# A change to a kernel

A Trainium2 kernel in raw Bass. Each change is traced through the code before it is run; then its result is given, and at the end why.

## The inputs

The reference program's inputs, by name, type and shape:

~~~text
x: float32 [16, 512, 128]
adj: float32 [512, 512]
L0_gnn_alpha_train: float32 [512]
L0_gnn_w: float32 [128, 128]
L0_gnn_d: float32 [128]
L0_gnn_fc_in_w: float32 [128, 128]
L0_gnn_fc_in_b: float32 [128]
L1_gnn_W1: float32 [128, 128]
L1_gnn_b1: float32 [128]
L1_gnn_W2: float32 [128, 128]
L1_gnn_b2: float32 [128]
~~~

## The kernel

This version passes the check below. Parts that the changes do not touch are left out, as marked.

~~~python
import math
import numpy as np
import concourse.bass as bass
from concourse import mybir
from contextlib import ExitStack
F32 = mybir.dt.float32
ALU = mybir.AluOpType
ACT = mybir.ActivationFunctionType
AX = mybir.AxisListType
P = 128
N = 512
T = N // P
# ... lines 13 to 19 left out
PACKED = [b for b in LEVELS if b < P]
# ... lines 21 to 25 left out
BIG = 1024.0
CHAIN = 8
PANEL = 16
SPARK = 1e-16
# ... lines 30 to 36 stand in the diff
INV = 7
def shape_constants():
    p = np.arange(P)
# ... lines 40 to 63 left out
class Chain:
    def __init__(self, eng, sem):
        self.eng, self.sem, self.n = eng, sem, 0
# ... lines 67 to 74 left out
    def mark(self, ins):
        self.post(ins)
        return self.n
    def wait(self, number):
        self.eng.wait_ge(self.sem, number)
# ... lines 80 to 86 left out
def wide(ap, n):
    return ap.unsqueeze(2).broadcast_to([ap.shape[0], ap.shape[1], n])
def eig_gnn(nc, x, adj, alpha, w, d, fcw, fcb, W1, b1, W2, b2, consts, out, stop=99):
    ctx = ExitStack()
    with ctx:
        def sb(name, shape):
            return ctx.enter_context(nc.sbuf_tensor(name, shape, F32))
        def sem(name):
# ... lines 95 to 101 stand in the diff
        base4 = sb("base4", [P, 3 * len(LEVELS) + 1, T])
        own = sb("own", [P, len(PACKED) + 1, P])
        sib = sb("sib", [P, INV, P])
        upper = sb("upper", [P, P])
        lower = sb("lower", [P, P])
        before = sb("before", [P, T, N])
# ... lines 108 to 122 left out
        wTd = sb("wTd", [P, D])
        fcwT = sb("fcwT", [P, D])
        cI = sb("cI", [P, P])
# ... lines 126 to 132 stand in the diff
        m3 = UR[:, T * N:2 * T * N].rearrange("p (t n) -> p t n", t=T)
        pairs = UR[:, :].rearrange("p (t n s) -> p t n s", t=T, s=2)
        flat = UR[:, :].rearrange("p (t m) -> p t m", t=T)
# ... lines 136 to 138 left out
        am = sb("am", [P, N + 8])
        qrow = sb("qrow", [P, N])
        small = sb("small", [P, 64])
        eye = big[:, 4608:5120].rearrange("p (a b) -> p a b", a=2)
        Vt = big[:, 2048:4096].rearrange("p (t n) -> p t n", t=T)
        lam = sb("lam", [P, T])
        junk = big[:, 4096:4608]
        cw = sb("cw", [P, 40])
# ... lines 147 to 158 left out
        degrees_ready = sem("degrees_ready")
        degree_roots_ready = sem("degree_roots_ready")
        inverse_roots_ready = sem("inverse_roots_ready")
# ... lines 162 to 175 stand in the diff
        rq_ready = sem("rq_ready")
        ucn_ready = sem("ucn_ready")
        bq_ready = sem("bq_ready")
# ... lines 179 to 196 left out
        panel_ready = sem("panel_ready")
        panel_copied = sem("panel_copied")
# ... lines 199 to 214 left out
        householder_chain = sem("householder_chain")
# ... lines 216 to 296 left out
        rows = [hT[:, i * 540:i * 540 + N + 2] for i in range(15)]
# ... lines 298 to 317 left out
        def back_unit(u):
            grp, m = u // T, u % T
            return grp, m, slice(grp * N, (grp + 1) * N)
# ... lines 321 to 336 left out
        def window(b, j):
            wl = max(b, P)
            w0 = j * P // wl * wl
            return slice(w0, w0 + wl)
        NOTE = small[:, 23:24]
        S0, RN, Q, RQ, HK, RB, SG, GT, GZ, INVB, NINVB, U1, TMP, P0, BETAQ, RB0, HAL = (small[:, i:i + 1] for i in range(17))
        NA, CY = small[:, 44:49], small[:, 50:52]
        XN, N2, AL = (NA[:, i:i + 1] for i in (2, 3, 4))
        corr, y, z, ucN, tcol, y0, acorr, yq = (c4[:, i, :] for i in range(8))
# ... lines 346 to 359 stand in the diff
            return slice((k + 1) // P, T)
        def window_of(k):
            tp = (k + 1) // P
            return tp, T - tp, (k + 1) % P
        def panels():
            for kb in range(PANEL, N - 1, PANEL):
                tp, n_on, pp = window_of(kb)
# ... lines 367 to 373 stand in the diff
                first_pair[k], current[k] = kb, (i + 1) % 2
        panel_at = {kb: (i, tp, n_on) for i, (kb, tp, n_on) in enumerate(panels())}
        narrow_from = next(k for k in range(N) if window_of(k)[1] == 1)
        last_wide = max(kb for kb in panel_at if panel_at[kb][2] > 1)
        ready_number, copied_number, rest_number = {}, {}, {}
        for kb, (index, t0, n0) in panel_at.items():
# ... lines 380 to 395 stand in the diff
            if kb in panel_at and k - kb < steps_of(panel_at[kb][2]):
                return (kb, k - kb) + panel_at[kb]
            return None
        def column_of(k, tiles, s):
            return pairs[:, tiles, k, s]
# ... lines 401 to 418 left out
        Mrow, AH = before, notafter
# ... lines 420 to 430 left out
        def _(sp):
# ... lines 432 to 448 left out
            sp.dma_start(own[:, :, :], consts["c_own"].rearrange("p (a b) -> p a b", a=len(PACKED) + 1)).then_inc(masks_loaded, 16)
# ... lines 450 to 453 left out
            for dst, name in ((before[:, :, :], "c_before"), (notafter[:, :, :], "c_notafter")):
# ... lines 455 to 458 left out
            for u in range(GROUPS * T):
                grp, m, cols = back_unit(u)
                sp.wait_ge(result_ready, 4 * (u + 1))
                sp.dma_start(out[4 * grp:4 * grp + 4, m * P:(m + 1) * P, :].rearrange("b p d -> p b d"),
                             xs[:, m, cols].rearrange("p (b d) -> p b d", b=4)).then_inc(result_written, 16)
            sp.wait_ge(result_written, 16 * GROUPS * T)
        @block.tensor
        def _(pe):
# ... lines 467 to 486 left out
            def euler():
                n = 0
                tile = lambda m: slice(m * P, (m + 1) * P)
# ... lines 490 to 539 left out
                for at, mat, width, since in ((1, Mt, 1, 0), (2, M2t, 1, 0), (3, M3t, 3, 0), (6, M3t, 3, 3)):
                    pe.wait_ge(euler_stored, n)
                    for m in range(T):
                        for j in range(T):
                            last = nc.tensor.matmul(ps[6 + n % 2][:, m * width:(m + 1) * width], mat[:, j, tile(m)],
                                                    ones_chain[:, j, since:since + width], start=(j == 0), stop=(j == T - 1))
# ... lines 546 to 568 left out
                for grp in range(4):
                    cols = slice(grp * N, (grp + 1) * N)
# ... lines 571 to 592 left out
                    for third in (2, 1, 0):
                        for m in range(T):
                            pe.wait_ge(euler_stored, n if m == 0 else n - 1)
                            if third < 2:
                                for j in range(T):
                                    nc.tensor.matmul(ps[6 + n % 2][:, :], M3t[:, j, tile(m)], h[:, j, cols] if third else middle[:, j, :],
                                                     start=(j == 0), stop=False)
                                    yield
                            if third == 0:
                                nc.tensor.matmul(ps[6 + n % 2][:, :].rearrange("p (b d) -> p b d", b=4), ident[:, 0:P],
                                                 offset_field[:, m:m + 1, :].broadcast_to([P, 4, D]), start=False, stop=False)
                            for i in range(4):
                                for r in range(STEP3):
                                    last = nc.tensor.matmul(ps[6 + n % 2][:, tile(i)], Zt[r][i][:, tile(m)], terms[STEP3 * third + r],
                                                            start=(third == 2 and r == 0), stop=(r == STEP3 - 1 and (third == 2 or i == 3)))
# ... lines 608 to 612 left out
            def reflected_product(k):
                tp, n_on, pp = window_of(k)
# ... lines 615 to 617 left out
                else:
                    pe.wait_ge(zq_ready, k + 1)
                    nc.tensor.matmul(ps[4][:, 64:66], z[:, 0:1].broadcast_to([P, P]), flat[:, tp, 2 * k:2 * k + 4:3],
                                     start=True, stop=True).then_inc(s_ready, 1)
            def keep_clock(halves):
                for _ in range(halves):
                    nc.tensor.matmul(ps[1][:, 0:2 * P].rearrange("p (a d) -> p a d", a=2), ident[:, 0:P],
                                     ident[:, 0:P].unsqueeze(1).broadcast_to([P, 2, P]), start=True, stop=True)
            state = euler()
            adds_done = 0
            for k in range(N - 1):
                tp, n_on, pp = window_of(k)
                first, npend = first_pair[k], k - first_pair[k]
                final = k == N - 2
                x_of = lambda j: pairs[:, j, k, 1:2]
                one = ident[:, pp:pp + 1]
                over = lambda col: col.broadcast_to([P, P])
                switched = k and current[k] != current[k - 1]
                def pivot_row():
                    if npend:
                        pe.wait_ge(r_ready, k)
                        nc.tensor.matmul(ps[4][:, 0:2 * npend], over(one), flat[:, tp, 2 * first:2 * k],
# ... lines 640 to 649 stand in the diff
                pe.wait_ge(x_ready, k + 1)
                if k and k <= narrow_from:
                    pe.wait_ge(zq_ready, k)
                if k:
                    pe.wait_ge(u_ready, k)
                for j in range(tp, T):
                    last = nc.tensor.matmul(ps[2][:, 0:2 * npend + 3], over(x_of(j)), flat[:, j, 2 * first:2 * k + 3],
                                            start=(j == tp), stop=(j == T - 1))
                last.then_inc(dots_ready, 1)
# ... lines 659 to 670 stand in the diff
                    tile_product(T - 1).then_inc(products_ready, 1)
                else:
# ... lines 673 to 679 stand in the diff
                        nc.tensor.matmul(ps[3][:, 0:1], narrow_mats[current[k]], x_of(tp),
                                         start=True, stop=True).then_inc(y0_ready, 1)
                    pivot_row()
                for _ in range(euler_units(k)[1]):
                    next(state, None)
                keep_clock(halves_of[k][1])
                stage = panel_stage(k)
# ... lines 687 to 693 stand in the diff
                        pe.wait_ge(r_ready, k)
                        if copied_before[kb]:
                            pe.wait_ge(panel_copied, copied_before[kb])
                        for j in range(t0, T):
                            last = nc.tensor.transpose(ps[5][0:2 * PANEL, j * P:(j + 1) * P],
                                                       flat[:, j, 2 * (kb - PANEL):2 * kb], ident[:, 0:P])
                        last.then_inc(panel_ready, 1)
                    if step == 1:
                        pe.wait_ge(panel_copied, copied_number[kb, "rows", 0])
                        nc.tensor.matmul(ps[5][0:2 * PANEL, cols], swap[:, :], panel_rows[0][:, cols],
                                         start=True, stop=True).then_inc(panel_ready, 1)
                    if n0 > 1:
                        if 0 <= step - 2 < n0:
# ... lines 707 to 718 stand in the diff
                                         start=True, stop=True).then_inc(panel_ready, 1)
                        adds_done += 1
                if final:
# ... lines 722 to 725 left out
                else:
                    pe.wait_ge(y_done, k + 1)
                    nc.tensor.matmul(ps[3][:, 8:10], over(y[:, 0:1]), flat[:, tp, 2 * k + 1:2 * k + 3],
# ... lines 729 to 750 left out
            def reflector_products():
                one = ident[:, 0:P]
                pe.wait_ge(triangles_ready, 2 * T)
                for s in range(INV):
# ... lines 755 to 757 left out
                    for grp in range(T):
                        o = slice(grp * P, (grp + 1) * P)
# ... lines 760 to 764 left out
                    for grp in range(T):
                        o = slice(grp * P, (grp + 1) * P)
# ... lines 767 to 774 left out
                for grp in range(T):
                    mine = slice(grp * P, (grp + 1) * P)
# ... lines 777 to 795 left out
            def coupling_rows(li):
                b = LEVELS[li]
                pe.wait_ge(couplings_z_ready, li + 1)
                if b < P:
                    nw = T * b
                    nc.tensor.matmul(ps[0][:, 0:nw], own[:, li, :], own_rhs[:, 0:nw], start=True, stop=True)
                    nc.tensor.matmul(ps[1][:, 0:nw], own[:, li, :], own_rhs[:, nw:2 * nw],
# ... lines 803 to 807 left out
            for li, b in enumerate(LEVELS):
# ... lines 809 to 813 left out
                if packed:
                    for i, bank in enumerate((ps[0], ps[2], ps[3])):
                        pe.wait_ge(permutation_ready, 3 * li + i + 1)
                        nc.tensor.matmul(bank[:, 0:nw], own[:, li, :], own_rhs[:, i * nw:(i + 1) * nw],
# ... lines 818 to 867 left out
                if not final:
                    pe.wait_ge(basis_t_stored, li + 1)
                    if packed:
                        last = nc.tensor.matmul(ps[2][:, 0:nw], own[:, li, :], coupled_basis[:, 0:nw], start=True, stop=True)
                    else:
                        for w0, wl, js in windows(b):
                            win = slice(w0, w0 + wl)
# ... lines 875 to 896 left out
                for w0, wl, js in windows(b):
                    win = slice(w0, w0 + wl)
                    for j in js:
                        for i in js:
                            lhs, rhs = (m3, A) if final else (A, m3)
# ... lines 902 to 906 left out
            def back(u):
                grp, m, cols = back_unit(u)
# ... lines 909 to 912 left out
                for j in range(T):
                    last = nc.tensor.matmul(ps[6 + u % 2][:, :], A[:, j, m * P:(m + 1) * P], h[:, j, cols],
# ... lines 915 to 952 left out
        def _(pool):
            z = Chain(pool, pool_chain)
            z.post(nc.gpsimd.memset(UR[:, :], 0.0))
# ... lines 956 to 964 left out
                units = nc.gpsimd.tensor_copy(pairs[:, t, t * P:(t + 1) * P, 0], ident[:, 0:P])
            units.then_inc(pairs_zeroed, 1)
            ts(cI[:, :], ident[:, 0:P], (1.0 - DT) / DT, None, ALU.mult)
# ... lines 968 to 974 stand in the diff
                ts(dcol[:, :], dcol[:, :], 0.0, 1.0, ALU.max, ALU.min).then_inc(constants_ready, 1)
                pool.wait_ge(gate_ready, 1)
                yield
                for j in range(T):
                    mine = slice(j * P, (j + 1) * P)
# ... lines 980 to 996 left out
            for k in range(N - 1):
                pool.wait_ge(root_ready, 2 * k + 2)
                z(ts(SG, AL, 0.0, 0.5, ALU.is_ge, ALU.subtract))
                tt(HAL, AL, SG, ALU.mult).then_inc(signs_ready, 1)
                z(ts(GZ, XN, 0.0, 0.5, ALU.is_le, ALU.subtract))
                tt(P0, GZ, SG, ALU.mult).then_inc(signs_ready, 1)
                ts(GT, XN, 0.0, None, ALU.is_gt).then_inc(signs_ready, 1)
                if k < N - 2:
                    pool.wait_ge(beta_ready, k + 1)
                    pool.wait_ge(signs_ready, 3 * k + 3)
                    z(tt(U1, AL, erow[:, k:k + 1], ALU.subtract))
# ... lines 1008 to 1013 left out
                if k % PANEL == PANEL - 1:
# ... lines 1015 to 1018 left out
            four = lambda m: m.unsqueeze(1).broadcast_to([P, T, P])
# ... lines 1020 to 1038 left out
        def _(act):
# ... lines 1040 to 1072 left out
            def euler():
                n = 0
                tile = lambda m: slice(m * P, (m + 1) * P)
# ... lines 1076 to 1112 left out
                for at, width in ((1, 1), (2, 1), (3, 3), (6, 3)):
# ... lines 1114 to 1116 left out
                    nc.scalar.activation(ones_chain[:, :, at:at + width], ps[6 + n % 2][:, 0:T * width].rearrange("p (t v) -> p t v", t=T),
# ... lines 1118 to 1132 left out
                for grp in range(4):
                    cols = slice(grp * N, (grp + 1) * N)
# ... lines 1135 to 1142 left out
                    for third in (2, 1, 0):
                        for m in range(T):
                            for _ in range(3 if third == 2 else 7):
                                yield
                            act.wait_ge(euler_ready, n + 1)
                            nc.scalar.activation(middle[:, m, :] if third == 1 else h[:, m, cols], ps[6 + n % 2][:, :],
# ... lines 1149 to 1151 left out
            def pair_mask(k):
                tp, n_on, pp = window_of(k)
                if pp < P - 1:
                    nc.scalar.activation(pair_masks[:, tp, :], lower[:, pp:pp + 2][:, ::-1], ACT.Copy).then_inc(masks_ready, 1)
                else:
                    nc.scalar.activation(pair_masks[:, tp + 1, 0:1], lower[:, 0:1], ACT.Copy).then_inc(masks_ready, 1)
            def panel_copy(k, what):
                stage = panel_stage(k)
# ... lines 1160 to 1207 stand in the diff
                if npend:
# ... lines 1209 to 1215 stand in the diff
                    nc.scalar.activation(pairs[:, tp, N - 1, 0:1], ident[:, 0:1], ACT.Copy, scale=0.0).then_inc(unit_cleared, 1)
                if k and window_of(k - 1)[0] != tp:
                    nc.scalar.activation(pairs[:, tp - 1, k, 0:1], ident[:, 0:1], ACT.Copy, scale=0.0)
                if not final:
# ... lines 1220 to 1223 left out
                        nc.scalar.activation(yq[:, 0:1], y[:, 0:1], ACT.Copy, scale=RQ).then_inc(yq_ready, 1)
                    if n_on > 1:
                        special = 0 if after else 1
# ... lines 1227 to 1236 stand in the diff
                        if special + 1 < n_on:
                            more = n_on - special - 1
                            nc.scalar.activation(tcol2[:, special + 1:n_on, :], y[:, special + 1:n_on].unsqueeze(2).broadcast_to([P, more, 2]),
# ... lines 1240 to 1248 left out
                    nc.scalar.activation(pairs[:, tp, k, 0:1], ident[:, pp:pp + 1], ACT.Identity, scale=U1,
                                         bias=pairs[:, tp, k, 0:1]).then_inc(u_ready, 1)
# ... lines 1251 to 1300 left out
            for j in range(T):
                nc.scalar.activation(Vt[:, j, :].rearrange("p (a b) -> p a b", a=T),
                                     ones[:, :].unsqueeze(1).broadcast_to([P, T, P]), ACT.Copy, scale=0.0).then_inc(vt_zeroed, 1)
# ... lines 1304 to 1309 left out
            for li, b in enumerate(LEVELS):
                act.wait_ge(z_squares_ready, li + 1)
                used = slice(1, min(T * b, N) + 1)
                nc.scalar.activation(rows[9][:, used], rows[4][:, used], ACT.Sqrt).then_inc(z_roots_ready, 1)
# ... lines 1314 to 1337 left out
                for i in range(T):
                    win = window(b, i)
                    last = nc.scalar.activation(A[:, i, win], ps[4 + i][:, win], ACT.Copy)
# ... lines 1341 to 1348 left out
            def unit_squares(u):
                grp, m, cols = back_unit(u)
                act.wait_ge(means_ready, u + 1)
                for i in range(4):
                    mine = slice(m * C + grp * N + i * D, m * C + grp * N + (i + 1) * D)
# ... lines 1354 to 1358 left out
            for n in range(B + 2):
# ... lines 1360 to 1364 left out
                if 2 <= n < 2 + T:
                    i = n - 2
                    act.wait_ge(vectors_transposed, i + 1)
                    nc.scalar.activation(A[:, i, :], ps[6 + i % 2][:, :], ACT.Copy).then_inc(vectors_t_stored, 1)
# ... lines 1369 to 1377 left out
        def _(dve):
# ... lines 1379 to 1390 left out
            c(tt(dgv, rs, dg, ALU.subtract))
# ... lines 1392 to 1404 left out
            c.post(ts(dd, pos, 1.0, None, ALU.subtract))
            half = c4[:, 12, :]
            c(ts(half, dis, -0.5, None, ALU.mult))
            for m in range(T):
                dve.wait_ge(adj_transposed, m + 1)
                c.post(tt(whole[:, m, :], ps[1 + m][:, :], m1[:, m, :], ALU.add))
            c.sync()
            dve.wait_ge(inverse_roots_row_ready, 1)
            for j in range(T):
                c.post(stt(out=whole[:, j, :], in0=whole[:, j, :], scalar=half[:, j:j + 1],
                           in1=ps[0][:, :], op0=ALU.mult, op1=ALU.mult))
            c.sync()
            for j in range(T):
                stt(out=whole[:, j, j * P:(j + 1) * P], in0=ident[:, 0:P],
                    scalar=dd[:, j:j + 1], in1=whole[:, j, j * P:(j + 1) * P],
                    op0=ALU.mult, op1=ALU.add).then_inc(rest_ready, 1)
# ... lines 1421 to 1423 left out
            dve.wait_ge(rest_ready, T)
            h_.post(nc.vector.tensor_copy(small[:, 40:41], whole[:, 0, 0:1]))
            h_.post(nc.vector.tensor_copy(pairs[:, 1:T, 0, :], whole[:, 1:T, 0:1].broadcast_to([P, T - 1, 2])))
            h_.post(tt(pairs[:, 0, 0, 0:1], whole[:, 0, 0:1], lower[:, 1:2], ALU.mult))
            h_.post(stt(out=pairs[:, 0, 0, 1:2], in0=whole[:, 0, 0:1], scalar=lower[:, 0:1], in1=sparks[:, 1, 1:2],
# ... lines 1429 to 1446 stand in the diff
                return h_.mark(stt(out=space[:, 0:2 * npend].rearrange("p (l s) -> p l s", s=2),
                                   in0=pairs[:, T - 1, first:first + npend, :], scalar=1.0, in1=swapped,
                                   op0=ALU.mult, op1=ALU.mult, accum_out=out[:, 0:1]))
            def next_column(k):
                first, npend = first_pair[k], k - first_pair[k]
                dve.wait_ge(pivot_row_ready, k)
                h_.wait(narrow_sum(acorr, first, npend, ps[4], am[:, 216:432]))
                at = k + 1 - (T - 1) * P
                return tt(AH[:, T - 1:T, k], narrow_mats[current[k]][:, at:at + 1], acorr[:, 0:1], ALU.add)
            def next_reflected(k):
                tp, n_on, pp = window_of(k)
                on, here = slice(tp, T), slice(0, n_on)
                dve.wait_ge(yq_ready, k + 1)
                dve.wait_ge(bq_ready, k + 1)
                stt(out=z[:, 0:1] if n_on == 1 else column_of(k, on, 1), in0=AH[:, on, k], scalar=BETAQ, in1=yq[:, here],
                    op0=ALU.mult, op1=ALU.subtract).then_inc(zq_ready, 1)
            def reflected_dot(k):
                tp, n_on, pp = window_of(k)
                on = slice(tp, T)
                if n_on > 1:
                    dve.wait_ge(zq_ready, k + 1)
                    dve.wait_ge(u_ready, k + 1)
                    stt(out=am[:, 508:508 + n_on], in0=column_of(k, on, 1), scalar=1.0, in1=column_of(k, on, 0),
                        op0=ALU.mult, op1=ALU.mult, accum_out=SPART).then_inc(z_ready, 1)
            state = {"added": 0}
            def half_dot(k):
                dve.wait_ge(s_ready, k)
                return h_.mark(ts(HK, ps[4][:, 64:65], RQ, -0.5, ALU.mult, ALU.mult))
            def inverse_root(k):
                dve.wait_ge(root_ready, 2 * k + 1)
                return h_.mark(nc.vector.reciprocal(RB0, S0))
            def reflected_pair(k, npend, has_hk):
                tb, nb, _ = window_of(k - 1)
                h_.wait(has_hk)
                has_fix = h_.mark(stt(out=ps[2][:, 2 * npend - 1:2 * npend], in0=NA[:, 0:1], scalar=HK,
                                      in1=NA[:, 1:2] if nb > 1 else ps[4][:, 65:66], op0=ALU.mult, op1=ALU.add))
                stt(out=column_of(k - 1, slice(tb, T), 1), in0=column_of(k - 1, slice(tb, T), 0), scalar=HK,
                    in1=column_of(k - 1, slice(tb, T), 1) if nb > 1 else z[:, 0:1],
                    op0=ALU.mult, op1=ALU.add).then_inc(r_ready, 1)
                return has_fix
            def panel_rests(k):
                stage = panel_stage(k)
# ... lines 1489 to 1501 stand in the diff
                first, npend = first_pair[k], k - first_pair[k]
# ... lines 1503 to 1513 stand in the diff
                if k:
                    has_hk = half_dot(k)
                dve.wait_ge(root_ready, 2 * k + 2)
                if k:
                    has_fix = reflected_pair(k, npend, has_hk)
                h_.wait(inverse)
                has_rn = h_.mark(stt(out=RN, in0=N2, scalar=RB0, in1=S0, op0=ALU.mult, op1=ALU.add))
                if npend:
                    dve.wait_ge(r_ready, k)
                    h_.wait(has_fix)
                    has_products = products(on, n_on, first, npend, ps[2], am[:, 0:216])
                h_.wait(has_rn)
                has_rb = h_.mark(nc.vector.reciprocal(RB, RN))
                dve.wait_ge(signs_ready, 3 * k + 1)
                has_q = h_.mark(stt(out=Q, in0=RN, scalar=HAL, in1=N2, op0=ALU.mult, op1=ALU.add))
                h_.wait(has_rb)
                dve.wait_ge(signs_ready, 3 * k + 2)
                stt(out=INVB, in0=P0, scalar=8.0, in1=RB, op0=ALU.mult, op1=ALU.mult).then_inc(invb_ready, 1)
                if npend:
                    dve.wait_ge(pivot_row_ready, k)
                    has_column = products(on, n_on, first, npend, ps[4], am[:, 216:432])
                    h_.wait(has_products)
                panel_rests(k)
                dve.wait_ge(product_parts_ready, k + 1)
                summed(y[:, here], n_on, npend, am[:, 0:216]).then_inc(y_done, 1)
# ... lines 1539 to 1541 left out
                stt(out=am[:, 504:504 + n_on], in0=y[:, here], scalar=1.0, in1=x_now,
                    op0=ALU.mult, op1=ALU.mult, accum_out=CY[:, 0:1]).then_inc(y_ready, 1)
                h_.wait(has_q)
                nc.vector.reciprocal(RQ, Q).then_inc(rq_ready, 1)
                has_ninvb = h_.mark(stt(out=NINVB, in0=P0, scalar=-8.0, in1=RB, op0=ALU.mult, op1=ALU.mult))
# ... lines 1547 to 1549 left out
                stt(out=uc2[:, here, :], in0=pairs[:, on, k, 1:2].broadcast_to([P, n_on, 2]), scalar=RQ, in1=pair_masks[:, on, :],
                    op0=ALU.mult, op1=ALU.mult).then_inc(ucn_ready, 1)
                dve.wait_ge(column_parts_ready, k + 1)
                if npend:
                    h_.wait(has_column)
                h_.post(summed(AH[:, on, k], n_on, npend, am[:, 216:432]))
                dve.wait_ge(cy_ready, k + 1)
                h_.wait(has_ninvb)
                has_tmp = h_.mark(stt(out=TMP, in0=NINVB, scalar=ps[3][:, 8:9], in1=ps[3][:, 9:10], op0=ALU.mult, op1=ALU.add))
                h_.wait(has_tmp)
# ... lines 1560 to 1562 left out
                off = on_next.start - tp
                stt(out=pairs[:, on_next, k + 1, :], in0=uc2[:, off:n_on, :], scalar=TMP, in1=tcol2[:, off:n_on, :],
                    op0=ALU.mult, op1=ALU.add).then_inc(x_ready, 1)
            def narrow_column(k):
                tp, n_on, pp = window_of(k)
                first, npend = first_pair[k], k - first_pair[k]
                final = k == N - 2
                x_now = column_of(k, slice(tp, T), 1)
# ... lines 1571 to 1576 left out
                if stage and stage[1] == 3:
                    kb, step, index, t0, n0 = stage
                    dve.wait_ge(panel_ready, ready_number[kb, 2])
                    tt(narrow_mats[(index + 1) % 2], narrow_mats[index % 2], ps[5][:, (T - 1) * P:N], ALU.add).then_inc(panel_added, 1)
                    state["added"] += 1
                if current[k] != current[k - 1]:
# ... lines 1583 to 1586 left out
                has_fix = reflected_pair(k, npend, has_hk)
                h_.wait(inverse)
                has_rn = h_.mark(stt(out=RN, in0=N2, scalar=RB0, in1=S0, op0=ALU.mult, op1=ALU.add))
                if not final:
                    dve.wait_ge(r_ready, k)
                    h_.wait(has_fix)
                    has_corr = narrow_sum(corr, first, npend, ps[2], am[:, 0:216])
                h_.wait(has_rn)
                has_rb = h_.mark(nc.vector.reciprocal(RB, RN))
                dve.wait_ge(signs_ready, 3 * k + 1)
                has_q = h_.mark(stt(out=Q, in0=RN, scalar=HAL, in1=N2, op0=ALU.mult, op1=ALU.add))
                if not final:
                    h_.wait(has_corr)
# ... lines 1600 to 1602 left out
                h_.wait(has_rb)
                has_ninvb = h_.mark(stt(out=NINVB, in0=P0, scalar=-8.0, in1=RB, op0=ALU.mult, op1=ALU.mult))
# ... lines 1605 to 1607 left out
                h_.wait(has_q)
                nc.vector.reciprocal(RQ, Q).then_inc(rq_ready, 1)
                masks = lower[:, pp:pp + 2][:, ::-1]
                h_.wait(has_ninvb)
                has_mb = h_.mark(tt(MBS, masks, NINVB.broadcast_to([P, 2]), ALU.mult))
                dve.wait_ge(rq_ready, k + 1)
                dve.wait_ge(x_ready, k + 1)
                stt(out=ucN[:, 0:2], in0=x_now[:, 0:1].broadcast_to([P, 2]), scalar=RQ, in1=masks,
                    op0=ALU.mult, op1=ALU.mult).then_inc(ucn_ready, 1)
                h_.wait(has_mb)
# ... lines 1618 to 1621 left out
                h_.wait(has_ninvb)
                has_tmp = h_.mark(stt(out=TMP, in0=NINVB, scalar=ps[3][:, 8:9], in1=ps[3][:, 9:10], op0=ALU.mult, op1=ALU.add))
                h_.wait(has_tmp)
                dve.wait_ge(ucn_ready, k + 1)
                stt(out=pairs[:, tp, k + 1, :], in0=ucN[:, 0:2], scalar=TMP, in1=tcol[:, 0:2],
                    op0=ALU.mult, op1=ALU.subtract).then_inc(x_ready, 1)
# ... lines 1628 to 1653 left out
            for j in range(T):
                first = max(j * P, 1)
# ... lines 1656 to 1664 left out
            h_.wait(has_products)
# ... lines 1666 to 1673 left out
            h_.wait(has_diagonals)
# ... lines 1675 to 1777 left out
            for li, b in enumerate(LEVELS):
# ... lines 1779 to 2016 left out
                def secular(at, left, right_gap, keep_bounds):
# ... lines 2018 to 2034 left out
                    g.wait(has_sum1)
# ... lines 2036 to 2042 left out
                    g.wait(has_ends)
# ... lines 2044 to 2047 left out
                    g.wait(has_sum2)
# ... lines 2049 to 2055 left out
                    g.wait(has_left)
                    g.post(tt(H, to_left, bb, ALU.mult))
                    has_distances = g.mark(tt(x2, bb, x2, ALU.subtract))
                    g.wait(has_side)
# ... lines 2060 to 2062 left out
                    g.wait(has_distances)
# ... lines 2064 to 2067 left out
                    g.wait(has_sum3)
                    g.post(tt(sum3, H, sum3, ALU.mult))
                    g.wait(has_products)
# ... lines 2071 to 2168 left out
            def back_sums(u):
                grp, m, cols = back_unit(u)
# ... lines 2171 to 2182 left out
            def unit_result(u):
                grp, m, cols = back_unit(u)
# ... lines 2185 to 2197 left out
            for n in range(B + 2):
# ... lines 2199 to 2203 left out
                if 1 <= n <= B:
                    dve.wait_ge(mlp_ready, n)
                    tt(h[:, :, (n - 1) * D:n * D], ps[4 + (n + 1) % 2][:, :].rearrange("p (m d) -> p m d", m=T),
                       b2_r[:, :].unsqueeze(1).broadcast_to([P, T, D]), ALU.add).then_inc(mlp_stored, 1)
# ... lines 2208 to 2235 left out
~~~

## The check

Each version is built for the chip and then run in the instruction-level simulator with its race detector on. The run must end, and the outputs must be finite and agree with the reference within bounds. A version can fail by a data race, a semaphore race, a deadlock, NaN or inf, wrong values, a read of memory that it has not written, or a refusal by the build. The simulator fills memory that was never written with NaN and refuses most reads of bytes that still belong to an earlier tile.

## Change 1, to the kernel above

~~~diff
--- before.py
+++ after.py
@@ -30,7 +30,7 @@
 STEP3 = 3
 EULER_GROUPS = 127
 EULER_UNITS = 551
-PARTS = 3
+PARTS = 1
 NORMS_AT_ONCE = 2
 NEWTON = 5
 SAFE = 2.0 ** -12
@@ -95,7 +95,7 @@
             return ctx.enter_context(nc.semaphore(name))
         ps = [ctx.enter_context(nc.psum_tensor(f"ps{i}", [P, N], F32)) for i in range(8)]
         ident = sb("ident", [P, P + 1])
-        big = sb("big", [P, 2 * PARTS * T * N // 2])
+        big = sb("big", [P, 6144])
         iota = big[:, 5632:6144]
         G = sb("G", [P, STEPS, P])
         leafsel = big[:, 5120:5632]
@@ -126,7 +126,7 @@
         sparks = sb("sparks", [P, P, 2])
         swap = sb("swap", [2 * PANEL, 2 * PANEL])
         A = big[:, 0:2048].rearrange("p (t n) -> p t n", t=T)
-        whole = big[:, 3072:5120].rearrange("p (t n) -> p t n", t=T)
+        whole = A
         AsT = sb("AsT", [P, T, N])
         UR = sb("UR", [P, 2 * T * N])
         U = UR[:, 0:T * N].rearrange("p (t n) -> p t n", t=T)
@@ -162,14 +162,11 @@
         inverse_roots_row_ready = sem("inverse_roots_row_ready")
         pairs_zeroed = sem("pairs_zeroed")
         x_ready = sem("x_ready")
-        split_ready = sem("split_ready")
-        x_copied = sem("x_copied")
         column_parts_ready = sem("column_parts_ready")
         products_ready = sem("products_ready")
         product_parts_ready = sem("product_parts_ready")
         masks_ready = sem("masks_ready")
         rest_ready = sem("rest_ready")
-        part_stored = sem("part_stored")
         panel_rest = sem("panel_rest")
         root_ready = sem("root_ready")
         r_ready = sem("r_ready")
@@ -346,14 +343,8 @@
         MB, SPART, MBS = small[:, 32:33], small[:, 33:34], small[:, 34:36]
         scratch = [junk[:, :], eye[:, :, :].rearrange("p a b -> p (a b)"), leafsel[:, :], iota[:, :]]
         panel_rows = [junk_a[0:2 * PANEL, :], qrow[0:2 * PANEL, :]]
-        in_halves = big[:, :].bitcast(BF16).rearrange("p (b q t n) -> p b q t n", b=2, q=PARTS, t=T)
-        parts = [in_halves[:, i] for i in range(2)]
-        narrow_mats = [own[:, i, :] for i in range(2)]
-        own16 = own[:, 2, :].bitcast(BF16)
-        ident16 = own16[:, 0:P]
-        pairs16 = UR[:, :].bitcast(BF16).rearrange("p (t n s h) -> p t n s h", t=T, s=2, h=2)
-        xsp = cw[:, 0:12].rearrange("p (t c) -> p t c", c=3)
-        xsp16 = cw[:, 0:12].bitcast(BF16).rearrange("p (t c h) -> p t c h", c=3, h=2)
+        parts = [big[:, 2048 * i:2048 * (i + 1)].rearrange("p (t n) -> p t n", t=T) for i in range(2)]
+        narrow_mats = [m[:, T - 1, (T - 1) * P:N] for m in parts]
         pair_masks, uc2, tcol2 = (cw[:, 12 + 8 * i:20 + 8 * i].rearrange("p (t s) -> p t s", s=2) for i in range(3))
         banks = [ps[0], ps[1], ps[5]]
         def tiles_on(k):
@@ -367,7 +358,7 @@
                 if kb + steps_of(n_on) < N - 1:
                     yield kb, tp, n_on
         def steps_of(n_on):
-            return 5 + n_on if n_on > 1 else 4
+            return 3 + n_on if n_on > 1 else 4
         first_pair, current = [0] * N, [0] * N
         for i, (kb, tp, n_on) in enumerate(panels()):
             for k in range(kb + steps_of(n_on), N):
@@ -380,16 +371,10 @@
             for step in range(steps_of(n0)):
                 if step < 2 or step - 2 < n0:
                     ready_number[kb, step] = len(ready_number) + 1
-                if n0 > 1 and 0 <= step - 5 < n0:
-                    copied_number[kb, "second", step - 5] = len(copied_number) + 1
                 if step in (1, 2):
                     copied_number[kb, "rows", step - 1] = len(copied_number) + 1
                 if n0 > 1 and 0 <= step - 3 < n0:
-                    copied_number[kb, "first", step - 3] = len(copied_number) + 1
-                if n0 > 1 and 0 <= step - 5 < n0:
-                    rest_number[kb, "third", step - 5] = len(rest_number) + 1
-                if n0 > 1 and 0 <= step - 4 < n0:
-                    rest_number[kb, "second", step - 4] = len(rest_number) + 1
+                    rest_number[kb, step - 3] = len(rest_number) + 1
         copied_before = {kb: copied_number[kb, "rows", 0] - 1 for kb in panel_at}
         def panel_stage(k):
             kb = k - k % PANEL
@@ -640,10 +625,8 @@
                                          start=True, stop=True).then_inc(pivot_row_ready, 1)
                 def tile_product(m):
                     for j in range(tp, T):
-                        for q in range(PARTS):
-                            last = nc.tensor.matmul(ps[3][:, 16 + 3 * m:19 + 3 * m], parts[current[k]][:, q, j, m * P:(m + 1) * P],
-                                                    xsp16[:, j, :, 1], start=(j == tp and q == 0),
-                                                    stop=(j == T - 1 and q == PARTS - 1))
+                        last = nc.tensor.matmul(ps[3][:, 16 + m:17 + m], parts[current[k]][:, j, m * P:(m + 1) * P],
+                                                x_of(j), start=(j == tp), stop=(j == T - 1))
                     return last
                 if k == narrow_from:
                     reflected_product(k - 1)
@@ -659,12 +642,8 @@
                 if n_on > 1:
                     if k:
                         reflected_product(k - 1)
-                    pe.wait_ge(split_ready, k + 1)
-                    pe.wait_ge(x_copied, k + 1)
-                    if k == 0:
-                        pe.wait_ge(part_stored, PARTS * T)
                     if switched:
-                        pe.wait_ge(panel_rest, rest_number[first, "third", panel_at[first][2] - 1])
+                        pe.wait_ge(panel_rest, rest_number[first, panel_at[first][2] - 1])
                     for m in range(tp, T - 1):
                         tile_product(m)
                     pivot_row()
@@ -673,7 +652,7 @@
                     if k > narrow_from:
                         reflected_product(k - 1)
                     else:
-                        pe.wait_ge(panel_copied, copied_number[last_wide, "first", panel_at[last_wide][2] - 1])
+                        pe.wait_ge(panel_rest, rest_number[last_wide, panel_at[last_wide][2] - 1])
                     if not final:
                         if switched:
                             pe.wait_ge(panel_added, adds_done)
@@ -687,7 +666,6 @@
                 if stage:
                     kb, step, index, t0, n0 = stage
                     cols = slice(t0 * P, N)
-                    old, new = parts[index % 2], parts[(index + 1) % 2]
                     if step == 0:
                         if adds_done:
                             pe.wait_ge(panel_added, adds_done)
@@ -707,12 +685,9 @@
                             i = step - 2
                             pe.wait_ge(panel_copied, copied_number[kb, "rows", 1])
                             if i > 2:
-                                pe.wait_ge(panel_rest, rest_number[kb, "third", i - 3])
-                            for q in range(PARTS):
-                                nc.tensor.matmul(banks[i % 3][:, cols], ident16, old[:, q, t0 + i, cols],
-                                                 start=(q == 0), stop=False)
+                                pe.wait_ge(panel_rest, rest_number[kb, i - 3])
                             nc.tensor.matmul(banks[i % 3][:, cols], panel_rows[0][:, (t0 + i) * P:(t0 + i + 1) * P],
-                                             panel_rows[1][:, cols], start=False, stop=True).then_inc(panel_ready, 1)
+                                             panel_rows[1][:, cols], start=True, stop=True).then_inc(panel_ready, 1)
                     elif step == 2:
                         pe.wait_ge(panel_copied, copied_number[kb, "rows", 1])
                         nc.tensor.matmul(ps[5][:, cols], panel_rows[0][:, cols], panel_rows[1][:, cols],
@@ -968,7 +943,6 @@
             nc.gpsimd.tensor_copy(swap[:, :].rearrange("p (l s) -> p l s", s=2),
                                   ident[0:2 * PANEL, 0:2 * PANEL].rearrange("p (l s) -> p l s", s=2)[:, :, ::-1])
             nc.gpsimd.memset(cw[:, 12:20], 1.0)
-            nc.gpsimd.tensor_copy(ident16, ident[:, 0:P])
             ts(sparks[:, :, 1], ident[:, 0:P], SPARK, None, ALU.mult).then_inc(constants_ready, 1)
             def preparations():
                 pool.wait_ge(weights_loaded, 16 * 8)
@@ -1160,48 +1134,33 @@
                 if not stage:
                     return
                 kb, step, index, t0, n0 = stage
-                i = {"rows": step - 1, "first": step - 3, "second": step - 5}[what]
+                i = step - 1
                 if (kb, what, i) not in copied_number:
                     return
-                cols, new = slice(t0 * P, N), parts[(index + 1) % 2]
-                if what == "rows":
-                    act.wait_ge(panel_ready, ready_number[kb, i])
-                    nc.scalar.activation(panel_rows[i][:, cols], ps[5][0:2 * PANEL, cols], ACT.Copy).then_inc(panel_copied, 1)
-                    return
-                if what == "first":
-                    act.wait_ge(panel_ready, ready_number[kb, i + 2])
-                    if kb == last_wide and i == n0 - 1:
-                        nc.scalar.activation(narrow_mats[(index + 1) % 2], banks[i % 3][:, (T - 1) * P:N], ACT.Copy)
-                else:
-                    act.wait_ge(panel_rest, rest_number[kb, what, i])
-                nc.scalar.activation(new[:, 0 if what == "first" else 1, t0 + i, cols], banks[i % 3][:, cols],
-                                     ACT.Copy).then_inc(panel_copied, 1)
+                cols = slice(t0 * P, N)
+                act.wait_ge(panel_ready, ready_number[kb, i])
+                nc.scalar.activation(panel_rows[i][:, cols], ps[5][0:2 * PANEL, cols], ACT.Copy).then_inc(panel_copied, 1)
             state = euler()
             act.wait_ge(tables_loaded, 16 * 2)
             act.wait_ge(constants_ready, 1)
             pair_mask(0)
-            for q in range(PARTS):
-                for j in range(T):
-                    act.wait_ge(rest_ready, q * T + j + 1)
-                    nc.scalar.activation(parts[0][:, q, j, :], whole[:, j, :], ACT.Copy).then_inc(part_stored, 1)
-            act.wait_ge(part_stored, PARTS * T)
+            act.wait_ge(rest_ready, T)
             for k in range(N - 1):
                 tp, n_on, pp = window_of(k)
                 on, here = slice(tp, T), slice(0, n_on)
                 first, npend = first_pair[k], k - first_pair[k]
                 final = k == N - 2
-                width = 2 * npend + 3
+                width = 2 * npend + 1
                 if n_on > 1:
                     act.wait_ge(x_ready, k + 1)
-                    nc.scalar.activation(xsp[:, on, 0], column_of(k, on, 1), ACT.Copy).then_inc(x_copied, 1)
                 for _ in range(euler_units(k - 1)[2] if k else 0):
                     next(state, None)
                 panel_copy(k, "rows")
                 if n_on > 1:
                     if k and current[k] != current[k - 1]:
-                        act.wait_ge(panel_rest, rest_number[first, "third", panel_at[first][2] - 1])
+                        act.wait_ge(panel_rest, rest_number[first, panel_at[first][2] - 1])
                     nc.scalar.activation(am[:, 216:216 + n_on * width].rearrange("p (t l) -> p t l", t=n_on)[:, :, 2 * npend:width],
-                                         parts[current[k]][:, :, on, k + 1].rearrange("p q t -> p t q"),
+                                         parts[current[k]][:, on, k + 1:k + 2],
                                          ACT.Copy).then_inc(column_parts_ready, 1)
                 act.wait_ge(dots_ready, k + 1)
                 nc.scalar.activation(S0, ps[2][:, 2 * npend + 1:2 * npend + 2], ACT.Sqrt).then_inc(root_ready, 1)
@@ -1209,7 +1168,6 @@
                     nc.scalar.activation(NA, ps[2][:, 2 * npend - 2:2 * npend + 3], ACT.Copy).then_inc(root_ready, 1)
                 else:
                     nc.scalar.activation(NA[:, 2:5], ps[2][:, 0:3], ACT.Copy).then_inc(root_ready, 1)
-                panel_copy(k, "second")
                 if norms_at(k, 0):
                     next(norms)
                 if final:
@@ -1227,10 +1185,9 @@
                         act.wait_ge(invb_ready, k + 1)
                         act.wait_ge(masks_ready, k + 1)
                         nc.scalar.activation(MBS, pair_masks[:, tp + special, :], ACT.Copy, scale=INVB).then_inc(mb_ready, 1)
-                        panel_copy(k, "first")
                         act.wait_ge(products_ready, k + 1)
                         nc.scalar.activation(am[:, 0:n_on * width].rearrange("p (t l) -> p t l", t=n_on)[:, :, 2 * npend:width],
-                                             ps[3][:, 16 + 3 * tp:16 + 3 * T].rearrange("p (t q) -> p t q", q=3),
+                                             ps[3][:, 16 + tp:16 + T].unsqueeze(2),
                                              ACT.Copy).then_inc(product_parts_ready, 1)
                         act.wait_ge(y_done, k + 1)
                         act.wait_ge(mb_ready, k + 1)
@@ -1429,18 +1386,14 @@
                         op0=ALU.mult, op1=ALU.add))
             h_.sync()
             nc.vector.memset(NOTE, 0.0).then_inc(x_ready, 1)
-            for q in range(PARTS - 1):
-                for j in range(T):
-                    dve.wait_ge(part_stored, q * T + j + 1)
-                    tt(whole[:, j, :], whole[:, j, :], parts[0][:, q, j, :], ALU.subtract).then_inc(rest_ready, 1)
             def products(tiles, n_on, first, npend, bank, space):
-                width = 2 * npend + 3
+                width = 2 * npend + 1
                 swapped = bank[:, 0:2 * npend].rearrange("p (l s) -> p l s", s=2)[:, :, ::-1]
                 mine = space[:, 0:n_on * width].rearrange("p (t l) -> p t l", t=n_on)
                 return h_.mark(tt(mine[:, :, 0:2 * npend].rearrange("p t (l s) -> p t l s", s=2), pairs[:, tiles, first:first + npend, :],
                                   swapped.unsqueeze(1).broadcast_to([P, n_on, npend, 2]), ALU.mult))
             def summed(out, n_on, npend, space):
-                width = 2 * npend + 3
+                width = 2 * npend + 1
                 return nc.vector.tensor_reduce(out, space[:, 0:n_on * width].rearrange("p (t l) -> p t l", t=n_on), AX.X, ALU.add)
             def narrow_sum(out, first, npend, bank, space):
                 swapped = bank[:, 0:2 * npend].rearrange("p (l s) -> p l s", s=2)[:, :, ::-1]
@@ -1489,13 +1442,11 @@
                 if not stage:
                     return
                 kb, step, index, t0, n0 = stage
-                cols, new = slice(t0 * P, N), parts[(index + 1) % 2]
-                for what, i in (("third", step - 5), ("second", step - 4)):
-                    if (kb, what, i) in rest_number:
-                        before = "first" if what == "second" else "second"
-                        dve.wait_ge(panel_copied, copied_number[kb, before, i])
-                        tt(banks[i % 3][:, cols] if what == "second" else new[:, 2, t0 + i, cols], banks[i % 3][:, cols],
-                           new[:, 0 if what == "second" else 1, t0 + i, cols], ALU.subtract).then_inc(panel_rest, 1)
+                cols, i = slice(t0 * P, N), step - 3
+                if (kb, i) in rest_number:
+                    dve.wait_ge(panel_ready, ready_number[kb, i + 2])
+                    tt(parts[(index + 1) % 2][:, t0 + i, cols], parts[index % 2][:, t0 + i, cols], banks[i % 3][:, cols],
+                       ALU.add).then_inc(panel_rest, 1)
             def wide_column(k):
                 tp, n_on, pp = window_of(k)
                 on, here = slice(tp, T), slice(0, n_on)
@@ -1503,11 +1454,8 @@
                 x_now = column_of(k, on, 1)
                 beta = erow[:, k:k + 1]
                 dve.wait_ge(x_ready, k + 1)
-                has_rest = h_.mark(tt(xsp[:, on, 1], x_now, pairs16[:, on, k, 1, 1], ALU.subtract))
                 if k:
                     next_reflected(k - 1)
-                h_.wait(has_rest)
-                tt(xsp[:, on, 2], xsp[:, on, 1], xsp16[:, on, 1, 1], ALU.subtract).then_inc(split_ready, 1)
                 if k:
                     reflected_dot(k - 1)
                 inverse = inverse_root(k)
~~~

### Trace

1. The diff, hunk by hunk.
- `PARTS` goes from 3 to 1. `big` becomes `[P, 6144]`; the old expression gave 2·3·4·512/2 = 6144, so the size is unchanged.
- `whole` moves from `big[3072:5120]` to `A`, columns 0:2048.
- Semaphores `split_ready`, `x_copied` and `part_stored` go.
- `parts` become two fp32 views, 0:2048 and 2048:4096. `narrow_mats` move from `own` into tile 3, columns 384:512, of each. The bf16 views and `xsp` go.
- `steps_of` becomes 3 + n_on for wide panels. Copies numbered "first" and "second" go, and `rest_number` is keyed `(kb, step - 3)`.
- PE: `tile_product` takes one fp32 matmul per j into `ps[3][:, 16+m]`; waits change; panel products lose the `ident16` term.
- Pool: the `ident16` copy goes.
- ACT: only "rows" copies remain, `width` is 2·npend+1, and the sources become one column wide.
- DVE: the splitting goes, `width` changes, and `panel_rests` adds old tile and bank into the new tile.

2. Does PE read `parts[0]` at k = 0 before it is written, now that `part_stored` is gone? The writers are the four `stt(out=whole[:, j, ...]).then_inc(rest_ready, 1)`. DVE runs `dve.wait_ge(rest_ready, T)`, later `h_.sync()`, then the `memset(NOTE)` that increments `x_ready`. PE runs `pe.wait_ge(x_ready, k + 1)`, value 1, before its products. ACT has `act.wait_ge(rest_ready, T)`. Earlier row scaling is closed by `c.sync()`. The data is ordered before all readers.

3. Does `whole = A` land on something live during setup? The new range is 0:2048. The printed views there are `A` and `parts[0]`. `m1`, which feeds `tt(whole[:, m, :], ps[1 + m], m1[:, m, :])`, is defined in left-out lines, so its place cannot be checked. No printed line puts it there.

4. `tile_product` by number. At k = 0, tp = 0: m = 0 writes `ps[3][:, 16:17]`, j = 0..3, start at j = 0, stop at j = 3; m = 3 writes column 19. ACT reads `ps[3][:, 16:20].unsqueeze(2)`, shape [128, 4, 1], after `products_ready`. Each start clears the whole bank's written bits, as the Trainium skill's PSUM page says, but every group is finished before the next starts, and cleared bits leave data intact. At k = 200, tp = 1, columns 17:20 are used. The operands are both fp32; the moving side `pairs[:, j, k, 1:2]` is [128, 1], the same form as the narrow product.

5. Does the loss of `split_ready` and `x_copied` free x too early? Column k slot 1 is produced under `x_ready` = k+1, which PE waits for. Its overwrite, in `next_reflected(k)`, happens on DVE at k+1. DVE has by then waited `product_parts_ready` ≥ k+1, which ACT posts after `products_ready`, which the last tile product posts. Matmuls complete in program order by the TensorE page, so all reads of x are over.

6. Width. The largest npend is just before a switch with n_on = 4: steps are 7, so npend is at most 16+6 = 22, width 45, and 4·45 = 180 < 216. ACT fills `2 * npend:width`, one element per tile; DVE fills the rest; `summed` reads exactly `n_on * width`. ACT's column source `parts[current[k]][:, on, k + 1:k + 2]` is [128, n_on, 1]. At k = 382 the column is 383, inside the tile. ACT still waits `x_ready` before overwriting `am`, after DVE's prior sums.

7. Panel kb = 16, n0 = 4, steps 0..6. Ready numbers are 1..6 for steps 0..5; PE posts the transpose, the swap and four products, also six. "rows" are 1 and 2, at steps 1 and 2. Rest numbers are 1..4 at steps 3..6. PE's product i = 3 at step 5 reuses `ps[0]` and waits rest 1, posted by DVE at step 3. DVE at step 3 waits `ready_number[16, 2]`, posted by PE at step 2. No cycle forms. The switch at k = 23 waits rest 4 on both PE and ACT.

8. The last wide panel is kb = 368, n0 = 2, steps 0..4, switching at 373, while `narrow_from` is 383. Narrow panels keep 4 steps and three ready numbers. A narrow PE entry waits for the last rest of `last_wide`, so the missing `narrow_mats` copy is covered: its T-1 tile was written by DVE's i = 1 add.

9. Is the arithmetic preserved? Formerly PE summed ident·old plus the product. Now the bank holds the product alone with start and stop, and DVE forms `parts[index % 2] + banks[i % 3]`. The narrow path used that sum already. The operand pair is one SBUF and one PSUM tensor, legal for VectorE. Columns t0·P:N nest across panels, so the old tile is valid throughout.

10. Does DVE read its own earlier `panel_rests` output without a wait, given that the VectorE page says program order does not secure it? At the switch PE waits `panel_rest`, then posts `products_ready`, ACT posts `product_parts_ready`, and DVE waits for it before the next panel's read. For the narrow reads the switch at 373 gives the same chain. Closed.

11. Is `ps[5]` overwritten early? `copied_before` now counts only "rows". The i = 2 bank is `ps[5]`, read by DVE. The next step 0 comes after PE's switch wait on the last, larger rest number, so that read is done. The same wait protects `ps[0]` across panels.

12. Does `keep_clock` hit `ps[1]` while i = 1 sits there? The bank is held from step 3 to DVE's read at step 4, where formerly it was held to step 6. For n0 = 2 the panel ends at step 4, and PE's next iteration begins only after DVE's later `x_ready`. `halves_of` is left out, so its zeros during panels cannot be confirmed; the occupied interval is nevertheless a subset of the old one.

13. Does `Vt`, 2048:4096, collide with `narrow_mats[1]`, at 3968:4096, live until the end? ACT clears `Vt` after the loop. Its final `dots_ready` wait, 511, follows PE's `x_ready` 511, hence DVE's work at k = 509 and PE's last narrow product. `scratch`, `junk`, `eye`, `leafsel` and `iota` all lie at 4096 or above, clear of both parts. `own` is now free of tridiagonal data, so its load is less constrained.

14. Weighing. Ordering, numbering and shapes all close on printed lines. The riskiest new access is DVE's `tt(parts[(index + 1) % 2]...)` reading a bank and the old part; `panel_ready` orders the bank and the switch wait on `panel_rest` orders the part's next readers. The residual doubt lies in left-out placements of `m1` and `halves_of`. The forecast is a pass.

Verdict before the run: it passes the check (chance of passing: 82 in 100).

### Result

The version passed the check. It also gave the right result on a Trainium2 chip.

## Why change 1 passed

A near version failed with a data race:

~~~text
RaceCondition: Single-core race (core 0)
WRITE(am) without proper synchronization with prior op READ(am) which is DVE instruction #49, but this WRITE is only synchronized with DVE instructions through #48.
Prior Instruction I-30474 : DVE TensorReduce wait:S[column_parts_ready]>=1 out=[dt.float32@notafter_set:[[2048, 128], [512, 4]]] in=[dt.float32@am_set+216:[[520, 128], [1, 4], [1, 1]]] op=AluOpType.add axis=AxisListType.X  update:S[householder_chain]++1
Current Instruction I-20358 : ACT Activation out=[dt.float32@am_set+218:[[520, 128], [3, 4]]] in=[dt.float32@big_set+2:[[6144, 128], [512, 4]], 0, 1, 0] func=ActivationFunctionType.Copy  update:S[column_parts_ready]++1
~~~

From that version to this one:

~~~diff
--- before.py
+++ after.py
@@ -1152,4 +1152,6 @@
                 final = k == N - 2
                 width = 2 * npend + 1
+                if n_on > 1:
+                    act.wait_ge(x_ready, k + 1)
                 for _ in range(euler_units(k - 1)[2] if k else 0):
                     next(state, None)
~~~

The easiest break is ACT's copy into `am[:, 216:...]`. DVE's `summed(AH[:, on, k], ...)` reads those columns, and the next trip's copy refills them. The change deletes the `xsp` copy but keeps `act.wait_ge(x_ready, k + 1)`, which the earlier passing kernel also had. That wait no longer guards an ACT read of x directly after it; it now holds back the `am` write.

The near version lacked it. Its message names the pair: DVE `TensorReduce` reading `am_set+216`, four elements one apart, so npend = 0 and k = 0; and ACT `Activation` writing `am_set+218` in steps of 3 from `big_set+2`, so npend = 1, width 3, column 2 and k = 1. Both touch element 218. ACT was synchronised through DVE #48, while the read is #49.

With the wait, ACT at k = 1 needs `x_ready` at 2. The memset of `NOTE` gives 1; the second increment is on the `stt` into `pairs[:, on_next, k + 1, :]`, issued on DVE after `summed`. The rule comes from the message: a write must be synchronised with a DVE instruction no earlier than the reader.

The new data path holds too: `panel_ready` orders DVE's add after the matmul, and the switch wait on `panel_rest` orders later readers.

The trace in hindsight. The forecast was right. Step 6 decided it in its last sentence, "ACT still waits `x_ready` before overwriting `am`", which is what the near version lacked. Step 14 ranked the panel add as riskiest instead; steps 7, 10 and 11 close that access. Recounted: npend 22, width 45, 4·45 = 180 below 216; switches at 23 and 373; `narrow_mats[1]` at 3968:4096. Step 3 rested on the unseen `m1` and step 12 on the unseen `halves_of`; step 13 depends partly on unseen lines around the end of the loop. The simulator pass settles these for the checked run, and the separate chip run gave the right result.

To carry over. When a change deletes an instruction that follows a wait, check whether that wait also keeps a later write on the same engine behind another engine's read of a reused buffer, here `am` under `x_ready`.
